# A change to a kernel

A Trainium2 kernel in raw Bass. Each change is traced through the code before it is run; then its result is given, and at the end why.

## The inputs

From the reference program:

~~~python
kernel_name = 'mk_lm_tower_d1_tok_ids1024_r4_02018a'
~~~

The reference program's inputs, by name, type and shape:

~~~text
x: int32 [2, 1024]
L0_tok_W: float32 [50257, 256]
L0_attn_Wqkv_w: float32 [768, 256]
L0_attn_Wqkv_b: float32 [768]
L0_attn_out_w: float32 [256, 256]
L0_attn_out_b: float32 [256]
L0_ffn_w1: float32 [8, 256, 1024]
L0_ffn_w2: float32 [8, 1024, 256]
~~~

## The kernel

This version passes the check below. Parts that the changes do not touch are left out, as marked.

~~~python
from contextlib import ExitStack
import concourse.bass as bass
from concourse import mybir
ACT = mybir.ActivationFunctionType
ALU = mybir.AluOpType
AX = mybir.AxisListType
F32 = mybir.dt.float32
BF16 = mybir.dt.bfloat16
I32 = mybir.dt.int32
P = 128
B = 2
S = 1024
D = 256
HD = 16
NEXP = 8
ROUNDS = 3
HG = 4
GROUPS = D // (HD * HG)
GW = HD * HG
BG = B * GROUPS
STEPS = ROUNDS * BG
TB = S // P
NT = B * TB
KS = 96
KM = 99
EPS = 1e-5
KEY_SCALE = HD ** -0.5
NEG = -10000.0
ROW_LOW = -3.0e38
NAT = []
for _i in range(TB):
    for _c in range(1 if _i < 4 else 2):
        _w = P * (_i + 1) if _i < 4 else (512 if _c == 0 else P * (_i - 3))
        _nh = 4 if _w == 128 else 2 if _w == 256 else 1
        for _h in range(0, HG, _nh):
            NAT.append((_i, _c, list(range(_h, _h + _nh)), 512 * _c, _w, _i < 4 or _c == 1))
NN = len(NAT)
QUADS = []
for _t in range(2):
    for _j in range(4 * (_t + 1)):
        _k = max(0, _j - 4 * _t)
        QUADS.append((_t, _j, 512 - P * _k, P * _k, _j >= 4 * _t))
NQ = len(QUADS)
def head_chunks(w):
    if w > 256:
        return [[0], [1], [2], [3]], 512
    return [[0, 1], [2, 3]], w
CHUNKS_TO = [0]
MASKS_TO = [0]
for _q in QUADS:
    CHUNKS_TO.append(CHUNKS_TO[-1] + len(head_chunks(_q[2])[0]))
    MASKS_TO.append(MASKS_TO[-1] + _q[4])
NC, NM = CHUNKS_TO[-1], MASKS_TO[-1]
RING3 = 3
ORDER = """
    A A
    B B A A B B V
    B A A B max1 V A B B A copy1
    B ctx0 A B A V ctx1
    B A A B V hi A
    B B V B A A rest B V copy0 A A
# ... lines 62 to 69 left out
def plan_step():
    plan, a, v = [], 0, -2
    chunks = iter([("st", qd, c) for qd in range(NQ) for c in range(len(head_chunks(QUADS[qd][2])[0]))])
    for word in ORDER.split():
        if word == "A":
            plan.append(("nat", a))
            a += 1
        elif word == "B":
            plan.append(next(chunks))
        elif word == "V":
            plan.append(("pv", v))
            v += 1
        elif word[-1].isdigit():
            plan.append((word[:-1], int(word[-1])))
        else:
            plan.append((word,))
    return plan
PLAN = plan_step()
NAT_HALF = sum(c[0] < 4 for c in NAT)
def plan_experts():
    order = [("turn", 2), ("turn", 3), ("mul", 2), ("turn", 4), ("mul", 3)]
    for e in range(5, NEXP):
        order += [("turn", e), ("mul", e - 1)]
    order.append(("mul", NEXP - 1))
    plan, c = [], 0
    for kind, e in order:
        for part in range(4):
            plan.append((kind, e, part))
            if order.index((kind, e)) >= 6:
                more = min(NN - c, 1 if kind == "turn" else 2)
                plan += [("nat", k) for k in range(c, c + more)]
                c += more
    plan += [("nat", k) for k in range(c, NN)]
    plan.insert(plan.index(("mul", NEXP - 1, 2)), ("max",))
    return plan
EXPERT_PLAN = plan_experts()
TAIL = [("out", a) for a in range(4)]
TAIL_AT = dict(zip((14, 19, 24, 29), range(len(TAIL))))
TAIL_FIRST = len(TAIL)
TAIL += [("norm", 0), ("norm", 1), ("norm", 2), ("norm", 3), ("ffn", 0), ("out", 4), ("out", 5),
         ("ffn", 1), ("out", 6), ("out", 7), ("ffn", 2), ("ffn", 3),
         ("norm", 4), ("norm", 5), ("ffn", 4), ("ffn", 5), ("norm", 6), ("norm", 7), ("ffn", 6), ("ffn", 7)]
TAIL_BANK = [3 + u % 3 if u < TAIL_FIRST else (3, 4, 5, 0, 1, 2)[(u - TAIL_FIRST) % 6] for u in range(len(TAIL))]
TAIL_BY_ACT = [kind == "norm" for u, (kind, _) in enumerate(TAIL)]
PIECES_Q = (0, 1, 2, 0, 1, 0)
PIECES_K = (0, 0, 0, 1, 1, 2)
LOADS = len(PIECES_Q) + len(PIECES_K) + 1
CWRITES = 8
QWRITES = 4
PROJ_WRITES = 48
WBASE = PROJ_WRITES // 3 * 16
def wait_alone(eng, sem, value, tally):
    eng.wait_ge(sem, value)
    eng.sem_inc(tally, 1)
class Step:
    def __init__(self, i, off):
        self.i, self.off = i, off
        self.n = 3 * i + off
        self.u = off % 3
        self.q = i + off // 3
    def bank(self, per_step, k):
        return (per_step * self.off + k) % RING3
    def add(self, d):
        return Step(self.i, self.off + d)
def over_steps(step):
    for n in range(STEPS):
        step(Step(0, n), has_ctx=n > 0, has_split=0 < n <= STEPS - BG, has_next=n < STEPS - 1)
def layer(nc, x, tok_w, wqkv, bqkv, out_w, out_b, w1, w2, out):
    with ExitStack() as ctx:
        def sb(name, shape, dt):
            return ctx.enter_context(nc.sbuf_tensor(name, shape, dt))
        def sem(name):
            return ctx.enter_context(nc.semaphore(name))
        q_d = nc.dram_tensor("q_parts", [BG, 3, 2, GW, 512], BF16, kind="Internal").ap()
        k_d = nc.dram_tensor("k_parts", [BG, 3, GW, S], BF16, kind="Internal").ap()
        v_d = nc.dram_tensor("v_ones", [BG, P, TB, 2 * GW], F32, kind="Internal").ap()
        ps = ctx.enter_context(nc.psum_tensor("ps", [P, 8, 512], F32))
        ST_BANK, NAT_BANK, PV_BANK, MISC_BANK = 0, 3, 6, 7
        W_BANK = (MISC_BANK, PV_BANK)
# ... lines 149 to 160 left out
        idx_f = sb("idx_f", [NT, P], F32)
        idx = sb("idx", [P, NT], I32)
        bias_row = sb("bias_row", [4, P], F32)
        bias_p = sb("bias_p", [4, P], F32)
        identf = sb("identf", [P, P], F32)
        identb = sb("identb", [P, P], BF16)
        mask_l = sb("mask_l", [P, P], BF16)
        mask_r = sb("mask_r", [P, P], BF16)
        stats = sb("stats", [P, NT, 6], F32)
        mv = sb("mv", [P, NT, 2], F32)
        var = sb("var", [P, NT], F32)
        std = sb("std", [P, NT], F32)
        rstd = sb("rstd", [P, NT], F32)
        hn = sb("hn", [P, 4, D], F32)
        vt = sb("vt", [P, 4, GROUPS, HG, 2, HD], F32)
        w12 = sb("w12", [P, 2, D], F32)
        work = sb("work", [P, 12288], F32)
        qst = sb("qst", [P, 3, HG * S], BF16)
        kst = sb("kst", [P, 3, HG * S], BF16)
        vst = sb("vst", [P, 3, TB, HG, 2 * HD], F32)
        mx = sb("mx", [P, HG, TB, 2], F32)
        negm = sb("negm", [P, 2, HG * 4], F32)
        mrest = sb("mrest", [P, 2, HG * 4], F32)
        msp = sb("msp", [P, 2, 3, HG * 4], BF16)
        mrow = sb("mrow", [48, 2, P], BF16)
        cT = sb("cT", [P, 2, 16, 32], F32)
        rden = sb("rden", [P, 2, 16], F32)
# ... lines 188 to 194 left out
        w1T = work[:, 8192:12288].rearrange("p (u k n) -> p u k n", u=2, k=8)
# ... lines 196 to 203 left out
        consts, ones_set = sem("consts"), sem("ones_set")
# ... lines 205 to 219 left out
        w_turned, w_evac = sem("w_turned"), sem("w_evac")
        w_mul, w_acc = sem("w_mul"), sem("w_acc")
        stack_in = [sem(f"stack_in{u}") for u in range(3)]
        max_in = [sem(f"max_in{T}") for T in range(2)]
        scratch = [sem(f"scratch{u}") for u in range(3)]
        nat_ready, nat_used = sem("nat_ready"), sem("nat_used")
        max_neg, max_split = sem("max_neg"), sem("max_split")
        max_turned, max_rows = sem("max_turned"), sem("max_rows")
        st_ready, exp_done, mask_done, prob_used = (sem("st_ready"), sem("exp_done"),
                                                    sem("mask_done"), sem("prob_used"))
        pv_copied = sem("pv_copied")
        ctx_turned, den_ready, ctx_ready = sem("ctx_turned"), sem("den_ready"), sem("ctx_ready")
        split_act, split_pool = sem("split_act"), sem("split_pool")
# ... lines 233 to 236 left out
        pool_tally, pe_tally = sem("pool_tally"), sem("pe_tally")
# ... lines 238 to 245 left out
        RING = 6
        def norm_ahead(kind, a, c):
            if kind == "turn" and a == 0:
                return 0
            return c + 1 if kind == "qk" and a == 0 and c < 3 else None
        by_dve = [j[0] == "v" for j in jobs]
        def copied(e, k):
            if by_dve[k]:
                e.wait_ge(job_dve, sum(by_dve[:k + 1]))
            else:
                e.wait_ge(job_act, k + 1 - sum(by_dve[:k + 1]))
        def tail_read(e, u):
            if TAIL_BY_ACT[u]:
                e.wait_ge(tail_act, sum(TAIL_BY_ACT[:u + 1]))
            else:
                e.wait_ge(tail_dve, u + 1 - sum(TAIL_BY_ACT[:u + 1]))
        block = ctx.enter_context(nc.Block())
        @block.sync
        def _(sp):
# ... lines 265 to 300 left out
            def max_to_stack(s, T):
                sp.wait_ge(max_rows, 2 * s.n + T + 1)
                for a in range(3):
                    dst = qst[KS + a:KS + a + 1, s.u, 2048 * T:2048 * (T + 1)].rearrange("p (r t) -> p r t", t=P)
                    sp.dma_start(dst, mrow[16 * a:16 * a + 16, T, :]).then_inc(max_in[T], 16)
# ... lines 306 to 314 left out
            def step(s, has_ctx, has_split, has_next, has_load=True):
                max_to_stack(s, 1)
                if has_load:
                    if has_ctx:
                        sp.wait_ge(prob_used, NQ * s.n)
                        sp.wait_ge(scratch[s.u], WBASE + 16 * CWRITES * (s.q - 1))
                    load(s.add(2))
                if has_ctx:
                    c = s.add(-1)
                    at = c.n % BG
                    if not has_split:
                        sp.wait_ge(scratch[c.u], WBASE + 16 * CWRITES * c.q)
                        context_out(c)
                if has_split:
                    sp.wait_ge(q_rows, 2 * c.n + 4)
                    for a in range(HG):
                        sp.dma_start(q_d[at].rearrange("x T (d h) t -> h (T d) x t", h=HG)[a],
                                     qT[32 * a:32 * a + 32]).then_inc(scratch[c.u], 16)
                    sp.sem_inc(scratch[c.u], 16 * (CWRITES - QWRITES))
                if has_next:
                    max_to_stack(s.add(1), 0)
# ... lines 336 to 340 left out
            for n in range(STEPS):
                step(Step(0, n), has_ctx=n > 0, has_split=0 < n <= STEPS - BG, has_next=n < STEPS - 1,
                     has_load=n < STEPS - 2)
            sp.wait_ge(scratch[(STEPS - 1) % 3], WBASE + 16 * CWRITES * ((STEPS - 1) // 3))
            context_out(Step(0, STEPS - 1))
            for a in range(NT // 2):
# ... lines 347 to 351 left out
        def _(pool):
            count = [0]
            def link(ins):
                count[0] += 1
                ins.then_inc(pchain, 1)
                pool.wait_ge(pchain, count[0])
            link(pool.memset(identf[:], 0.0))
            pool.affine_select(out=identf[:], in_=identf[:], compare_op=ALU.not_equal, fill=1.0,
                               base=0, pattern=[[-1, P]], channel_multiplier=1).then_inc(consts, 1)
            pool.wait_ge(consts, 1)
            pool.tensor_copy(identb[:], identf[:]).then_inc(consts, 1)
            link(pool.memset(mask_l[:], 0.0))
            pool.affine_select(out=mask_l[:], in_=mask_l[:], compare_op=ALU.not_equal, fill=125.0,
                               base=0, pattern=[[-1, P]], channel_multiplier=1).then_inc(consts, 1)
            link(pool.memset(mask_r[:], 0.0))
            pool.affine_select(out=mask_r[:], in_=mask_r[:], compare_op=ALU.is_ge, fill=NEG / 125.0,
                               base=0, pattern=[[-1, P]], channel_multiplier=1).then_inc(consts, 1)
            pool.memset(vt[:], 1.0).then_inc(consts, 1)
            pool.wait_ge(idx_ready, 1)
            for k in range(NT):
                pool.indirect_dma_start(
                    out=h[:, k, :], out_offset=None, in_=tok_w,
                    in_offset=bass.IndirectOffsetOnAxis(ap=idx[:, k:k + 1], axis=0)).then_inc(gathered[k // 4], 16)
            def load_w1(e):
                if e >= 4:
                    pool.wait_ge(w_turned, 4 * (e - 1))
                pool.dma_start(w1b[:, e % 2], w1[e].rearrange("(k p) n -> p k n", p=P)).then_inc(w1_loaded[e % 2], 16)
            def load_w2(e):
                if e >= 4:
                    pool.wait_ge(w_mul, e - 1)
                pool.dma_start(w2b[:, e % 2], w2[e].rearrange("(k p) n -> p k n", p=P)).then_inc(w2_loaded[e % 2], 16)
            pool.wait_ge(w_mul, 2)
            for e in range(2, 4):
                load_w1(e)
                load_w2(e)
            pool.wait_ge(consts, 5)
            for u in range(2):
                pool.memset(kst[KS:KM, u, :], 1.0).then_inc(ones_set, 1)
                pool.wait_ge(ones_set, u + 1)
            pool.wait_ge(hn_ready, 4)
            pool.wait_ge(in_b, 16 * 2)
            pool.tensor_tensor(h[:], h[:], bias_o[:].unsqueeze(1).broadcast_to([P, NT, D]),
                               ALU.add).then_inc(h_biased, 1)
            pool.wait_ge(h_biased, 1)
            for r in range(4):
                pool.wait_ge(part_out[r], 16 * 8)
            pool.memset(kst[KS:KM, 2, :], 1.0).then_inc(ones_set, 1)
            pool.wait_ge(ones_set, 3)
            load_w1(4)
            for e in range(5, NEXP):
                load_w1(e)
                load_w2(e - 1)
            load_w2(NEXP - 1)
            def split_max(s, T):
                done = 8 * s.n + 4 * T
                wait_alone(pool, max_neg, 2 * s.n + T + 1, pool_tally)
                if not (isinstance(s.n, int) and s.n == 0):
                    wait_alone(pool, max_turned, 2 * s.n + T - 1, pool_tally)
                pool.tensor_copy(msp[:, T, 0, :], negm[:, T]).then_inc(max_split, 1)
                wait_alone(pool, max_split, done + 1, pool_tally)
                pool.tensor_tensor(mrest[:, T], negm[:, T], msp[:, T, 0, :], ALU.subtract).then_inc(max_split, 1)
                wait_alone(pool, max_split, done + 2, pool_tally)
                pool.tensor_copy(msp[:, T, 1, :], mrest[:, T]).then_inc(max_split, 1)
                wait_alone(pool, max_split, done + 3, pool_tally)
                pool.tensor_tensor(msp[:, T, 2, :], mrest[:, T], msp[:, T, 1, :], ALU.subtract).then_inc(max_split, 1)
            def step(s, has_ctx, has_split, has_next):
                c = s.add(-1)
                for what, *at in PLAN:
                    if what == "parts" and has_next:
                        split_max(s.add(1), at[0])
                    if what == "st" and QUADS[at[0]][4] and at[1] == len(head_chunks(QUADS[at[0]][2])[0]) - 1:
                        qd = at[0]
                        pitch = head_chunks(QUADS[qd][2])[1]
                        wait_alone(pool, exp_done, NC * s.n + CHUNKS_TO[qd + 1], pool_tally)
                        v = prob[:, qd % 3, 0:HG * pitch].rearrange("p (h c) -> p h c", c=pitch)[:, :, 0:P]
                        pool.affine_select(out=v, in_=v, compare_op=ALU.is_ge, fill=0.0, base=0,
                                           pattern=[[0, HG], [1, P]], channel_multiplier=-1).then_inc(mask_done, 1)
                    if what == "rest" and has_split:
                        wait_alone(pool, split_act, 2 * c.n + 1, pool_tally)
                        pool.tensor_tensor(crest[:], cn[:], qn[:, 0], ALU.subtract).then_inc(split_pool, 1)
                    if what == "low" and has_split:
                        wait_alone(pool, split_act, 2 * c.n + 2, pool_tally)
                        wait_alone(pool, q_rows, 2 * c.n + 2, pool_tally)
                        pool.tensor_tensor(qn[:, 2], crest[:], qn[:, 1], ALU.subtract).then_inc(split_pool, 1)
            split_max(Step(0, 0), 0)
            split_max(Step(0, 0), 1)
            over_steps(step)
        @block.scalar
        def _(act):
            for e in range(2):
                act.dma_start(w1b[:, e], w1[e].rearrange("(k p) n -> p k n", p=P)).then_inc(w_first[e], 16)
                act.wait_ge(in_w, 16 * 10)
                act.dma_start(w2b[:, e], w2[e].rearrange("(k p) n -> p k n", p=P)).then_inc(w_second[e], 16)
            def w_copies(e, r):
                for k in range(4):
                    act.wait_ge(w_turned, 4 * e + k + 1)
                    act.copy(w1T[:, r, 2 * k:2 * k + 2, :].rearrange("p a n -> p (a n)"),
                             ps[:, (4 * e + k) % 3, :]).then_inc(w_evac, 1)
            def make_mid(x_n):
                act.wait_ge(x_rest, x_n + 1)
                act.copy(parts[x_n % 4][:, 1, :], rs[:, x_n % 3, :]).then_inc(x_mid, 1)
            act.wait_ge(bias_ready, 1)
            x_n = 0
            for k, (kind, a, c) in enumerate(jobs):
# ... lines 456 to 464 left out
                if not by_dve[k]:
                    act.wait_ge(job_done, k + 1)
                    bank = ps[:, k % RING, :]
                    if kind == "qk":
                        if x_n >= 3:
                            act.wait_ge(x_rest, x_n - 2)
                        act.activation(xs[:, x_n % 3, :], bank, ACT.Identity, bias=bias_qk[:, a:a + 1],
                                       scale=1.0 if a < 2 else KEY_SCALE).then_inc(job_act, 1)
                    elif kind == "wqkv":
                        w = 512 if c == 0 else 256
                        act.copy(wT[:, a, 512 * c:512 * c + w], bank[:, 0:w]).then_inc(job_act, 1)
                    elif kind == "wo":
                        act.copy(woT[:].rearrange("p k n -> p (k n)"), bank).then_inc(job_act, 1)
                    else:
                        act.copy(xT[:, :, 256 * a:256 * a + 256],
                                 bank.rearrange("p (k n) -> p k n", k=2)).then_inc(job_act, 1)
                if kind == "qk":
                    copied(act, k)
                    if x_n >= 4:
                        act.wait_ge(part_out[x_n % 4], 32 * (x_n // 4))
                    act.copy(parts[x_n % 4][:, 0, :], xs[:, x_n % 3, :]).then_inc(x_hi, 1)
                    if a >= 1:
                        make_mid(x_n - 1)
                    x_n += 1
                if kind == "v" and a % 2 == 0:
                    make_mid(x_n - 1)
            for e in range(2, NEXP):
                w_copies(e, e % 2)
            def tail_roots(n, count):
                act.wait_ge(e_var, n + count)
                act.activation(std[:, 4 * n:4 * (n + count)], var[:, 4 * n:4 * (n + count)],
                               ACT.Sqrt).then_inc(e_std, count)
            def copy_max(s, T):
                act.wait_ge(max_turned, 2 * s.n + T + 1)
                if not (isinstance(s.n, int) and s.n == 0):
                    act.wait_ge(max_in[T], 48 * s.n)
                act.copy(mrow[:, T, :], misc_bf[0:48, 0:P]).then_inc(max_rows, 1)
            def exps(s, qd, ci):
                w = QUADS[qd][2]
                chunks, pitch = head_chunks(w)
                if ci == 0 and not (isinstance(s.n, int) and NQ * s.n + qd < 3):
                    act.wait_ge(prob_used, NQ * s.n + qd - 2)
                ch, n = CHUNKS_TO[qd] + ci, len(chunks[ci])
                act.wait_ge(st_ready, NC * s.n + ch + 1)
                src = ps[:, ST_BANK + s.bank(NC, ch), 0:n * w].rearrange("p (h c) -> p h c", c=w)
                first = chunks[ci][0] * pitch
                dst = prob[:, qd % 3, first:first + n * pitch].rearrange("p (h c) -> p h c", c=pitch)[:, :, 0:w]
                act.activation(dst, src, ACT.Exp).then_inc(exp_done, 1)
            def step(s, has_ctx, has_split, has_next):
                c = s.add(-1)
                for what, *at in PLAN:
                    if what == "st":
                        exps(s, *at)
                    if what == "hi" and has_split:
                        act.wait_ge(ctx_ready, 2 * c.n + 2)
                        act.wait_ge(q_rows, 2 * c.n + 1)
                        act.copy(qn[:, 0], cn[:]).then_inc(split_act, 1)
                    if what == "mid" and has_split:
                        act.wait_ge(split_pool, 2 * c.n + 1)
                        act.copy(qn[:, 1], crest[:]).then_inc(split_act, 1)
                    if what == "max" and at[0] == 0 and has_next:
                        copy_max(s.add(1), 0)
                    if what == "max" and at[0] == 1:
                        copy_max(s, 1)
            copy_max(Step(0, 0), 0)
            over_steps(step)
            tail_roots(0, 2)
            for u in range(TAIL_FIRST, len(TAIL)):
                kind, a = TAIL[u]
                if (kind, a) in (("norm", 4), ("norm", 6)):
                    tail_roots(a // 2, 1)
                if TAIL_BY_ACT[u]:
                    act.wait_ge(tail_done, u + 1)
                    act.copy(xT[:, :, 256 * a:256 * a + 256],
                             ps[:, TAIL_BANK[u], :].rearrange("p (k n) -> p k n", k=2)).then_inc(tail_act, 1)
        @block.vector
        def _(dve):
            count = [0]
            def link(ins):
                count[0] += 1
                ins.then_inc(dchain, 1)
                dve.wait_ge(dchain, count[0])
            def norm_stats(n, ready):
                for k in range(4 * n, 4 * n + 4):
                    last = dve.bn_stats(stats[:, k, :], h[:, k, :])
                link(last)
                for k in range(4 * n, 4 * n + 4):
                    last = dve.bn_aggr(mv[:, k, :], stats[:, k, :])
                link(last)
                dve.tensor_scalar_add(var[:, 4 * n:4 * n + 4], mv[:, 4 * n:4 * n + 4, 1], EPS).then_inc(ready, 1)
            def normalise(n, root, dst):
                dve.wait_ge(root, n + 1)
                link(dve.reciprocal(rstd[:, 4 * n:4 * n + 4], std[:, 4 * n:4 * n + 4]))
                for k in range(4 * n, 4 * n + 4):
                    last = dve.tensor_scalar(dst[:, k % dst.shape[1], :], h[:, k, :], mv[:, k, 0:1], rstd[:, k:k + 1],
                                             ALU.subtract, ALU.mult)
                return last
# ... lines 562 to 564 left out
            dve.tensor_copy(bias_p[:].rearrange("m (g d h) -> m g d h", d=HD, h=HG),
                            bias_row[:].rearrange("m (g h d) -> m g d h", h=HG, d=HD)).then_inc(rows_ready, 1)
            dve.wait_ge(rows_turned, 1)
            dve.tensor_copy(idx[:], misc[:, 0:NT]).then_inc(idx_ready, 1)
# ... lines 569 to 574 left out
            def make_rest(x_n):
                dve.wait_ge(x_hi, x_n + 1)
                if x_n >= 3:
                    dve.wait_ge(x_lo, x_n - 2)
                dve.tensor_tensor(rs[:, x_n % 3, :], xs[:, x_n % 3, :], parts[x_n % 4][:, 0, :],
                                  ALU.subtract).then_inc(x_rest, 1)
            def make_low(x_n):
                dve.wait_ge(x_mid, x_n + 1)
                dve.tensor_tensor(parts[x_n % 4][:, 2, :], rs[:, x_n % 3, :], parts[x_n % 4][:, 1, :],
                                  ALU.subtract).then_inc(x_lo, 1)
            def w_add(e, r, first=False):
                dve.wait_ge(w_mul, e + 1)
                if not first:
                    dve.wait_ge(w_acc, e)
                dve.tensor_tensor(w12[:], w12[:], ps[:, W_BANK[r], :].rearrange("p (m n) -> p m n", m=2), ALU.add).then_inc(w_acc, 1)
            x_n = 0
            for k, (kind, a, c) in enumerate(jobs):
                n = norm_ahead(kind, a, c)
                if n is not None:
                    dve.wait_ge(gathered[n], 64)
                    norm_stats(n, var_ready)
                    if n >= 1:
                        dve.wait_ge(job_done, jobs.index(("turn", 2 * n - 1, 0)) + 1)
                    normalise(n, std_ready, hn).then_inc(hn_ready, 1)
                if kind == "turn" and a == 0:
# ... lines 600 to 606 left out
                if kind == "v":
                    if a % 2 == 0:
                        make_low(x_n - 1)
                    dve.wait_ge(job_done, k + 1)
                    for r in range(2):
                        blk = 2 * a + r
                        if blk < 4:
                            dve.wait_ge(consts, 5)
                        else:
                            dve.wait_ge(vt_out[blk % 4], 16 * (blk // 4))
                        last = dve.tensor_tensor(
                            vt[:, blk % 4, :, :, 0, :],
                            ps[:, k % RING, 256 * r:256 * r + 256].rearrange("p (g h d) -> p g h d", g=GROUPS, h=HG),
                            bias_v[:].rearrange("p (g h d) -> p g h d", g=GROUPS, h=HG), ALU.add)
                    last.then_inc(job_dve, 1)
            def row_max(s, c):
                i, half, heads, k0, w, diag = NAT[c]
                dve.wait_ge(nat_ready, NN * s.n + c + 1)
                if c == 0 and not (isinstance(s.n, int) and s.n == 0):
                    dve.wait_ge(max_neg, 2 * s.n)
                src = ps[:, NAT_BANK + s.bank(NN, c), 0:w * len(heads)].rearrange("p (h c) -> p h c", c=w)
                dve.tensor_reduce(mx[:, heads[0]:heads[-1] + 1, i, half], src, AX.X, ALU.max).then_inc(nat_used, 1)
            def finish_max(s, T):
                dve.wait_ge(nat_used, NN * s.n + (NN if T else NAT_HALF))
                if not (isinstance(s.n, int) and s.n == 0):
                    dve.wait_ge(max_split, 8 * s.n + 4 * T - 4)
                dve.tensor_reduce(negm[:, T].rearrange("p (h i) -> p h i", h=HG), mx[:, :, 4 * T:4 * T + 4, :],
                                  AX.X, ALU.max, negate=True).then_inc(max_neg, 1)
            def turn_context(s, T):
                dve.wait_ge(prob_used, NQ * s.n + (4 if T == 0 else NQ))
                if not (isinstance(s.n, int) and s.n == 0):
                    dve.wait_ge(ctx_ready, 2 * s.n)
                dve.transpose(cT[:, T].rearrange("p k c -> p (k c)"), ps[:, PV_BANK, :]).then_inc(pv_copied, 1)
            def divide(s, T, split):
                dve.wait_ge(pv_copied, 2 * s.n + T + 1)
                dve.reciprocal(rden[:, T], cT[:, T, :, HD]).then_inc(den_ready, 1)
                dve.wait_ge(den_ready, 2 * s.n + T + 1)
                if T == 0 and split:
                    dve.wait_ge(q_rows, 2 * s.n + 2)
                elif T == 0:
                    dve.wait_ge(q_rows, 2 * (STEPS - BG) + 2)
                    if not (isinstance(s.n, int) and s.n == STEPS - BG):
                        dve.wait_ge(ctx_turned, s.n - (STEPS - BG))
                dve.tensor_tensor(cn[:, :, T, :], cT[:, T, :, 0:HD], rden[:, T].unsqueeze(2).broadcast_to([P, 16, HD]),
                                  ALU.mult).then_inc(ctx_ready, 1)
            def turn_parts(s, lo):
                if lo:
                    dve.wait_ge(split_pool, 2 * s.n + 2)
                    dve.transpose(qT[:, 2], qn[:, 2].rearrange("p k T d -> p (k T d)")).then_inc(q_rows, 1)
                    return
                dve.wait_ge(split_act, 2 * s.n + 2)
                p = s.add(-1)
                dve.wait_ge(scratch[p.u], WBASE + 16 * CWRITES * (p.q + 1))
                dve.transpose(qT[:, 0:2].rearrange("p a t -> p (a t)"),
                              qn[:, 0:2].rearrange("p a k T d -> p (a k T d)")).then_inc(q_rows, 1)
            def turn_last(s):
                dve.wait_ge(ctx_ready, 2 * s.n + 2)
                p = s.add(-1)
                dve.wait_ge(scratch[p.u], WBASE + 16 * CWRITES * (p.q + 1))
                dve.transpose(ctxT[:], cn[:].rearrange("p k T d -> p (k T d)")).then_inc(ctx_turned, 1)
            def tail_unit(u):
                kind, a = TAIL[u]
                if TAIL_BY_ACT[u]:
                    return
                bank = ps[:, TAIL_BANK[u], :].rearrange("p (k n) -> p k n", k=2)
                dve.wait_ge(tail_done, u + 1)
                dve.tensor_tensor(h[:, 2 * a:2 * a + 2, :], h[:, 2 * a:2 * a + 2, :], bank, ALU.add).then_inc(tail_dve, 1)
                if kind == "out":
                    tail_read(dve, u)
                    for k in range(2 * a, 2 * a + 2):
                        last = dve.bn_stats(stats[:, k, :], h[:, k, :])
                    link(last)
                    for k in range(2 * a, 2 * a + 2):
                        last = dve.bn_aggr(mv[:, k, :], stats[:, k, :])
                    link(last)
                    if a % 2 == 1:
                        n = a // 2
                        dve.tensor_scalar_add(var[:, 4 * n:4 * n + 4], mv[:, 4 * n:4 * n + 4, 1], EPS).then_inc(e_var, 1)
            def tail_norm(n):
                normalise(n, e_std, hn2).then_inc(e_hn, 1)
            def step(s, has_ctx, has_split, has_next):
                for what, *at in PLAN:
                    if what == "nat" and not has_next:
                        if at[0] == 0:
                            dve.wait_ge(h_biased, 1)
                        if at[0] in TAIL_AT:
                            tail_unit(TAIL_AT[at[0]])
                    if what == "nat" and has_next:
                        row_max(s.add(1), at[0])
                        if at[0] in (NAT_HALF - 1, NN - 1):
                            finish_max(s.add(1), at[0] // (NN - 1))
                    if what == "copy" and (at[0] == 0 or has_ctx):
                        turn_context(s if at[0] == 0 else s.add(-1), at[0])
                    if what == "ctx" and has_ctx:
                        divide(s.add(-1), at[0], has_split)
                    if what == "qt" and has_split:
                        turn_parts(s.add(-1), at[0])
                    if what == "qt" and at[0] == 0 and has_ctx and not has_split:
                        turn_last(s.add(-1))
            for what, at, *part in [u for u in EXPERT_PLAN if u[0] != "max"]:
                if what == "nat":
                    row_max(Step(0, 0), at)
                    if at in (NAT_HALF - 1, NN - 1):
                        finish_max(Step(0, 0), at // (NN - 1))
                if what == "mul" and part[0] == 3:
                    w_add(at, at % 2)
            over_steps(step)
            last_step = Step(0, STEPS - 1)
            divide(last_step, 0, False)
            tail_norm(0)
# ... lines 717 to 725 left out
        def _(pe):
            pe.wait_ge(consts, 1)
            pe.wait_ge(rows_ready, 2)
            pe.transpose(misc[:, 0:NT], idx_f[:], identf[0:NT, 0:NT])
            pe.transpose(misc[:, NT:NT + 4], bias_p[:], identf[0:4, 0:4]).then_inc(rows_turned, 1)
            def turn_w(e, part):
                r = e % 2
                if part == 0:
                    if e < 2:
                        pe.wait_ge(w_first[r], 16)
                    else:
                        pe.wait_ge(w1_loaded[r], 16 * (e // 2))
                if 4 * e + part >= 3:
                    pe.wait_ge(w_evac, 4 * e + part - 2)
                for k in range(2 * part, 2 * part + 2):
                    for kc in range(2):
                        at = 256 * (k % 2) + P * kc
                        last = pe.transpose(ps[:, (4 * e + part) % 3, at:at + P],
                                            w1b[:, r, kc, P * k:P * (k + 1)], identf[:])
                last.then_inc(w_turned, 1)
            def mul_w(e, part):
                r, m, half = e % 2, part // 2, part % 2
                if part == 0:
# ... lines 749 to 801 left out
                last.then_inc(job_done, 1)
            for k in range(len(jobs) - RING, len(jobs)):
                copied(pe, k)
            def row_scores(s, c):
                i, half, heads, k0, w, diag = NAT[c]
                if not (isinstance(s.n, int) and NN * s.n + c < 3):
                    pe.wait_ge(nat_used, NN * s.n + c - 2)
                for x_h, a in enumerate(heads):
                    q0 = 2048 * (i // 4) + 512 * a + P * (i % 4)
                    o = ps[:, NAT_BANK + s.bank(NN, c), x_h * w:(x_h + 1) * w]
                    last = pe.matmul(o, qst[0:KS, s.u, q0:q0 + P],
                                     kst[0:KS, s.u, S * a + k0:S * a + k0 + w], start=True, stop=not diag)
                    if diag:
                        last = pe.matmul(o[:, w - P:w], mask_l[:], mask_r[:], start=False, stop=True)
                last.then_inc(nat_ready, 1)
            def key_scores(s, qd, ci):
                T, j, w, off, diag = QUADS[qd]
                chunks, pitch = head_chunks(w)
                ch = CHUNKS_TO[qd] + ci
                if j == 0 and ci == 0:
                    pe.wait_ge(max_in[T], 48 * (s.n + 1))
                if not (isinstance(s.n, int) and NC * s.n + ch < 3):
                    pe.wait_ge(exp_done, NC * s.n + ch - 2)
                for x_h, a in enumerate(chunks[ci]):
                    t0 = 2048 * T + 512 * a + off
                    last = pe.matmul(ps[:, ST_BANK + s.bank(NC, ch), x_h * w:(x_h + 1) * w],
                                     kst[0:KM, s.u, S * a + P * j:S * a + P * (j + 1)],
                                     qst[0:KM, s.u, t0:t0 + w], start=True, stop=True)
                last.then_inc(st_ready, 1)
# ... lines 831 to 842 left out
            def turn_max(s, T):
                wait_alone(pe, max_split, 8 * s.n + 4 * T + 4, pe_tally)
                pe.transpose(misc_bf[0:48, 0:P], msp[:, T].rearrange("p a r -> p (a r)"), identb[:]).then_inc(max_turned, 1)
            def tail_unit(u):
                kind, a = TAIL[u]
                bank = ps[:, TAIL_BANK[u], :]
                before = [v for v in range(u) if TAIL_BANK[v] == TAIL_BANK[u]]
                if before:
                    tail_read(pe, before[-1])
                elif u < TAIL_FIRST:
                    pe.wait_ge(nat_used, NN * STEPS)
                if kind == "norm":
                    pe.wait_ge(e_hn, a // 2 + 1)
                    for kc in range(2):
                        for r in range(2):
                            last = pe.transpose(bank[:, 256 * kc + P * r:256 * kc + P * (r + 1)],
                                                hn2[:, 2 * a + r, kc * P:(kc + 1) * P], identf[:])
                else:
                    if kind == "ffn":
                        tail_read(pe, TAIL.index(("norm", a)))
                    else:
                        for u, count in enumerate((7, 7, 6) if a < 4 else (8, 8, 8)):
                            pe.wait_ge(scratch[u], WBASE + 16 * CWRITES * count)
                    w = woT if kind == "out" else w12
                    for r in range(2):
                        k = 2 * a + r
                        for kc in range(2):
                            last = pe.matmul(bank[:, D * r:D * (r + 1)], xT[:, kc, k * P:(k + 1) * P], w[:, kc, :],
                                             start=(kc == 0), stop=(kc == 1))
                last.then_inc(tail_done, 1)
            def step(s, has_ctx, has_split, has_next):
                nxt, c = s.add(1), s.add(-1)
                for what, *at in PLAN:
                    if what == "nat" and not has_next and at[0] in TAIL_AT:
                        tail_unit(TAIL_AT[at[0]])
                    if what == "nat" and has_next:
                        if at[0] == 0:
                            pe.wait_ge(stack_in[nxt.u], 16 * LOADS * (nxt.q + 1))
                        row_scores(nxt, at[0])
                    if what == "st":
                        key_scores(s, *at)
                    if what == "pv" and (at[0] >= 0 or has_ctx):
                        values(*((s, at[0]) if at[0] >= 0 else (c, NQ + at[0])))
                    if what == "max" and at[0] == 0 and has_next:
                        pe.wait_ge(max_rows, 2 * s.n + 2)
                        turn_max(nxt, 0)
                    if what == "max" and at[0] == 1:
                        pe.wait_ge(max_rows, 2 * s.n + 1)
                        turn_max(s, 1)
            pe.wait_ge(consts, 5)
            for what, *at in EXPERT_PLAN:
                if what == "turn":
                    turn_w(*at)
                if what == "mul":
                    mul_w(*at)
                if what == "nat":
# ... lines 899 to 901 left out
                if what == "max":
                    pe.wait_ge(w_acc, NEXP - 1)
                    turn_max(Step(0, 0), 0)
            pe.wait_ge(ones_set, 3)
            pe.wait_ge(w_evac, 4 * NEXP)
            pe.wait_ge(w_acc, NEXP)
            over_steps(step)
            last_step = Step(0, STEPS - 1)
# ... lines 910 to 913 left out
def kernel(**inputs):
# ... lines 915 to 921 left out
    for name in names:
        a = np.ascontiguousarray(inputs[name])
        arrays[f"in_{name}"] = a
        args.append(nc.dram_tensor(f"in_{name}", a.shape, mybir.dt.from_np(a.dtype), kind="ExternalInput").ap())
    args.append(nc.dram_tensor("out", (B, S, D), F32, kind="ExternalOutput").ap())
# ... lines 927 to 929 left out
~~~

## The check

Each version is built for the chip and then run in the instruction-level simulator with its race detector on. The run must end, and the outputs must be finite and agree with the reference within bounds. A version can fail by a data race, a semaphore race, a deadlock, NaN or inf, wrong values, a read of memory that it has not written, or a refusal by the build. The simulator fills memory that was never written with NaN and refuses most reads of bytes that still belong to an earlier tile.

## Change 1, to the kernel above

~~~diff
--- before.py
+++ after.py
@@ -27,14 +27,21 @@
 KEY_SCALE = HD ** -0.5
 NEG = -10000.0
 ROW_LOW = -3.0e38
-NAT = []
-for _i in range(TB):
-    for _c in range(1 if _i < 4 else 2):
-        _w = P * (_i + 1) if _i < 4 else (512 if _c == 0 else P * (_i - 3))
-        _nh = 4 if _w == 128 else 2 if _w == 256 else 1
-        for _h in range(0, HG, _nh):
-            NAT.append((_i, _c, list(range(_h, _h + _nh)), 512 * _c, _w, _i < 4 or _c == 1))
+def row_units(i):
+    units = []
+    for c, w in ((0, min(P * i, 512)), (1, P * i - 512)):
+        if w > 0:
+            nh = 4 if w == 128 else 2 if w == 256 else 1
+            units += [(i, c, list(range(h, h + nh)), 512 * c, w, False) for h in range(0, HG, nh)]
+    return units
+def diagonal(i):
+    return (i, 2, list(range(HG)), P * i, P, True)
+NAT = [diagonal(0), diagonal(1)] + row_units(1) + [diagonal(2), diagonal(3)] + row_units(2) + row_units(3)
+for _i in (4, 6):
+    NAT += [diagonal(_i)] + row_units(_i) + [diagonal(_i + 1)] + row_units(_i + 1)
 NN = len(NAT)
+ND = sum(c[5] for c in NAT)
+DIAG_TO = [sum(c[5] for c in NAT[:k]) for k in range(NN + 1)]
 QUADS = []
 for _t in range(2):
     for _j in range(4 * (_t + 1)):
@@ -52,6 +59,9 @@
     MASKS_TO.append(MASKS_TO[-1] + _q[4])
 NC, NM = CHUNKS_TO[-1], MASKS_TO[-1]
 RING3 = 3
+NAT_HALF = sum(c[0] < 4 for c in NAT)
+DIAG_AT = {min(k + 6, NAT_HALF - 1 if k < NAT_HALF else NN): k for k in range(NN) if NAT[k][5]}
+FIRST_ROWS = next(k for k in range(NN) if not NAT[k][5])
 ORDER = """
     A A
     B B A A B B V
@@ -85,7 +95,6 @@
             plan.append((word,))
     return plan
 PLAN = plan_step()
-NAT_HALF = sum(c[0] < 4 for c in NAT)
 def plan_experts():
     order = [("turn", 2), ("turn", 3), ("mul", 2), ("turn", 4), ("mul", 3)]
     for e in range(5, NEXP):
@@ -100,7 +109,7 @@
                 plan += [("nat", k) for k in range(c, c + more)]
                 c += more
     plan += [("nat", k) for k in range(c, NN)]
-    plan.insert(plan.index(("mul", NEXP - 1, 2)), ("max",))
+    plan.insert(plan.index(("mul", NEXP - 1, 2)), ("max", 0))
     return plan
 EXPERT_PLAN = plan_experts()
 TAIL = [("out", a) for a in range(4)]
@@ -164,8 +173,7 @@
         bias_p = sb("bias_p", [4, P], F32)
         identf = sb("identf", [P, P], F32)
         identb = sb("identb", [P, P], BF16)
-        mask_l = sb("mask_l", [P, P], BF16)
-        mask_r = sb("mask_r", [P, P], BF16)
+        dg = sb("dg", [P, 4, HG, P], F32)
         stats = sb("stats", [P, NT, 6], F32)
         mv = sb("mv", [P, NT, 2], F32)
         var = sb("var", [P, NT], F32)
@@ -178,7 +186,7 @@
         qst = sb("qst", [P, 3, HG * S], BF16)
         kst = sb("kst", [P, 3, HG * S], BF16)
         vst = sb("vst", [P, 3, TB, HG, 2 * HD], F32)
-        mx = sb("mx", [P, HG, TB, 2], F32)
+        mx = sb("mx", [P, HG, TB, 3], F32)
         negm = sb("negm", [P, 2, HG * 4], F32)
         mrest = sb("mrest", [P, 2, HG * 4], F32)
         msp = sb("msp", [P, 2, 3, HG * 4], BF16)
@@ -223,6 +231,8 @@
         max_in = [sem(f"max_in{T}") for T in range(2)]
         scratch = [sem(f"scratch{u}") for u in range(3)]
         nat_ready, nat_used = sem("nat_ready"), sem("nat_used")
+        diag_copied, diag_masked = sem("diag_copied"), sem("diag_masked")
+        diag_max = sem("diag_max")
         max_neg, max_split = sem("max_neg"), sem("max_split")
         max_turned, max_rows = sem("max_turned"), sem("max_rows")
         st_ready, exp_done, mask_done, prob_used = (sem("st_ready"), sem("exp_done"),
@@ -360,12 +370,6 @@
                                base=0, pattern=[[-1, P]], channel_multiplier=1).then_inc(consts, 1)
             pool.wait_ge(consts, 1)
             pool.tensor_copy(identb[:], identf[:]).then_inc(consts, 1)
-            link(pool.memset(mask_l[:], 0.0))
-            pool.affine_select(out=mask_l[:], in_=mask_l[:], compare_op=ALU.not_equal, fill=125.0,
-                               base=0, pattern=[[-1, P]], channel_multiplier=1).then_inc(consts, 1)
-            link(pool.memset(mask_r[:], 0.0))
-            pool.affine_select(out=mask_r[:], in_=mask_r[:], compare_op=ALU.is_ge, fill=NEG / 125.0,
-                               base=0, pattern=[[-1, P]], channel_multiplier=1).then_inc(consts, 1)
             pool.memset(vt[:], 1.0).then_inc(consts, 1)
             pool.wait_ge(idx_ready, 1)
             for k in range(NT):
@@ -384,7 +388,7 @@
             for e in range(2, 4):
                 load_w1(e)
                 load_w2(e)
-            pool.wait_ge(consts, 5)
+            pool.wait_ge(consts, 3)
             for u in range(2):
                 pool.memset(kst[KS:KM, u, :], 1.0).then_inc(ones_set, 1)
                 pool.wait_ge(ones_set, u + 1)
@@ -397,11 +401,6 @@
                 pool.wait_ge(part_out[r], 16 * 8)
             pool.memset(kst[KS:KM, 2, :], 1.0).then_inc(ones_set, 1)
             pool.wait_ge(ones_set, 3)
-            load_w1(4)
-            for e in range(5, NEXP):
-                load_w1(e)
-                load_w2(e - 1)
-            load_w2(NEXP - 1)
             def split_max(s, T):
                 done = 8 * s.n + 4 * T
                 wait_alone(pool, max_neg, 2 * s.n + T + 1, pool_tally)
@@ -414,9 +413,16 @@
                 pool.tensor_copy(msp[:, T, 1, :], mrest[:, T]).then_inc(max_split, 1)
                 wait_alone(pool, max_split, done + 3, pool_tally)
                 pool.tensor_tensor(msp[:, T, 2, :], mrest[:, T], msp[:, T, 1, :], ALU.subtract).then_inc(max_split, 1)
+            def mask_diagonal(s, c):
+                d = DIAG_TO[c]
+                wait_alone(pool, diag_copied, ND * s.n + d + 1, pool_tally)
+                pool.affine_select(out=dg[:, d % 4], in_=dg[:, d % 4], compare_op=ALU.is_ge, fill=NEG, base=0,
+                                   pattern=[[0, HG], [-1, P]], channel_multiplier=1).then_inc(diag_masked, 1)
             def step(s, has_ctx, has_split, has_next):
                 c = s.add(-1)
                 for what, *at in PLAN:
+                    if what == "nat" and has_next and NAT[at[0]][5]:
+                        mask_diagonal(s.add(1), at[0])
                     if what == "parts" and has_next:
                         split_max(s.add(1), at[0])
                     if what == "st" and QUADS[at[0]][4] and at[1] == len(head_chunks(QUADS[at[0]][2])[0]) - 1:
@@ -433,7 +439,15 @@
                         wait_alone(pool, split_act, 2 * c.n + 2, pool_tally)
                         wait_alone(pool, q_rows, 2 * c.n + 2, pool_tally)
                         pool.tensor_tensor(qn[:, 2], crest[:], qn[:, 1], ALU.subtract).then_inc(split_pool, 1)
-            split_max(Step(0, 0), 0)
+            for what, at, *part in EXPERT_PLAN:
+                if what == "turn" and part[0] == 3 and at in range(2, NEXP - 2):
+                    load_w1(at + 2)
+                if what == "mul" and part[0] == 3 and at in range(2, NEXP - 2):
+                    load_w2(at + 2)
+                if what == "nat" and NAT[at][5]:
+                    mask_diagonal(Step(0, 0), at)
+                if what == "max":
+                    split_max(Step(0, 0), 0)
             split_max(Step(0, 0), 1)
             over_steps(step)
         @block.scalar
@@ -442,11 +456,13 @@
                 act.dma_start(w1b[:, e], w1[e].rearrange("(k p) n -> p k n", p=P)).then_inc(w_first[e], 16)
                 act.wait_ge(in_w, 16 * 10)
                 act.dma_start(w2b[:, e], w2[e].rearrange("(k p) n -> p k n", p=P)).then_inc(w_second[e], 16)
+            def w_copy(e, r, k):
+                act.wait_ge(w_turned, 4 * e + k + 1)
+                act.copy(w1T[:, r, 2 * k:2 * k + 2, :].rearrange("p a n -> p (a n)"),
+                         ps[:, (4 * e + k) % 3, :]).then_inc(w_evac, 1)
             def w_copies(e, r):
                 for k in range(4):
-                    act.wait_ge(w_turned, 4 * e + k + 1)
-                    act.copy(w1T[:, r, 2 * k:2 * k + 2, :].rearrange("p a n -> p (a n)"),
-                             ps[:, (4 * e + k) % 3, :]).then_inc(w_evac, 1)
+                    w_copy(e, r, k)
             def make_mid(x_n):
                 act.wait_ge(x_rest, x_n + 1)
                 act.copy(parts[x_n % 4][:, 1, :], rs[:, x_n % 3, :]).then_inc(x_mid, 1)
@@ -488,8 +504,6 @@
                     x_n += 1
                 if kind == "v" and a % 2 == 0:
                     make_mid(x_n - 1)
-            for e in range(2, NEXP):
-                w_copies(e, e % 2)
             def tail_roots(n, count):
                 act.wait_ge(e_var, n + count)
                 act.activation(std[:, 4 * n:4 * (n + count)], var[:, 4 * n:4 * (n + count)],
@@ -510,9 +524,17 @@
                 first = chunks[ci][0] * pitch
                 dst = prob[:, qd % 3, first:first + n * pitch].rearrange("p (h c) -> p h c", c=pitch)[:, :, 0:w]
                 act.activation(dst, src, ACT.Exp).then_inc(exp_done, 1)
+            def copy_diagonal(s, c):
+                d = DIAG_TO[c]
+                act.wait_ge(nat_ready, NN * s.n + c + 1)
+                if not (isinstance(s.n, int) and ND * s.n + d < 4):
+                    act.wait_ge(diag_max, ND * s.n + d - 3)
+                act.copy(dg[:, d % 4].rearrange("p h c -> p (h c)"), ps[:, NAT_BANK + s.bank(NN, c), :]).then_inc(diag_copied, 1)
             def step(s, has_ctx, has_split, has_next):
                 c = s.add(-1)
                 for what, *at in PLAN:
+                    if what == "nat" and has_next and NAT[at[0]][5]:
+                        copy_diagonal(s.add(1), at[0])
                     if what == "st":
                         exps(s, *at)
                     if what == "hi" and has_split:
@@ -526,6 +548,11 @@
                         copy_max(s.add(1), 0)
                     if what == "max" and at[0] == 1:
                         copy_max(s, 1)
+            for what, at, *part in EXPERT_PLAN:
+                if what == "turn":
+                    w_copy(at, at % 2, part[0])
+                if what == "nat" and NAT[at][5]:
+                    copy_diagonal(Step(0, 0), at)
             copy_max(Step(0, 0), 0)
             over_steps(step)
             tail_roots(0, 2)
@@ -611,7 +638,7 @@
                     for r in range(2):
                         blk = 2 * a + r
                         if blk < 4:
-                            dve.wait_ge(consts, 5)
+                            dve.wait_ge(consts, 3)
                         else:
                             dve.wait_ge(vt_out[blk % 4], 16 * (blk // 4))
                         last = dve.tensor_tensor(
@@ -622,12 +649,24 @@
             def row_max(s, c):
                 i, half, heads, k0, w, diag = NAT[c]
                 dve.wait_ge(nat_ready, NN * s.n + c + 1)
-                if c == 0 and not (isinstance(s.n, int) and s.n == 0):
+                if c == FIRST_ROWS and not (isinstance(s.n, int) and s.n == 0):
                     dve.wait_ge(max_neg, 2 * s.n)
                 src = ps[:, NAT_BANK + s.bank(NN, c), 0:w * len(heads)].rearrange("p (h c) -> p h c", c=w)
                 dve.tensor_reduce(mx[:, heads[0]:heads[-1] + 1, i, half], src, AX.X, ALU.max).then_inc(nat_used, 1)
+            def diagonal_max(s, c):
+                i, d = NAT[c][0], DIAG_TO[c]
+                dve.wait_ge(diag_masked, ND * s.n + d + 1)
+                dve.tensor_reduce(mx[:, :, i, 2], dg[:, d % 4], AX.X, ALU.max).then_inc(diag_max, 1)
+            def rows(s, c):
+                if not NAT[c][5]:
+                    row_max(s, c)
+                if c in DIAG_AT:
+                    diagonal_max(s, DIAG_AT[c])
+                if c in (NAT_HALF - 1, NN - 1):
+                    finish_max(s, c // (NN - 1))
             def finish_max(s, T):
-                dve.wait_ge(nat_used, NN * s.n + (NN if T else NAT_HALF))
+                dve.wait_ge(nat_used, (NN - ND) * s.n + (NN - ND if T else NAT_HALF - DIAG_TO[NAT_HALF]))
+                dve.wait_ge(diag_max, ND * s.n + (ND if T else DIAG_TO[NAT_HALF]))
                 if not (isinstance(s.n, int) and s.n == 0):
                     dve.wait_ge(max_split, 8 * s.n + 4 * T - 4)
                 dve.tensor_reduce(negm[:, T].rearrange("p (h i) -> p h i", h=HG), mx[:, :, 4 * T:4 * T + 4, :],
@@ -692,22 +731,16 @@
                         if at[0] in TAIL_AT:
                             tail_unit(TAIL_AT[at[0]])
                     if what == "nat" and has_next:
-                        row_max(s.add(1), at[0])
-                        if at[0] in (NAT_HALF - 1, NN - 1):
-                            finish_max(s.add(1), at[0] // (NN - 1))
-                    if what == "copy" and (at[0] == 0 or has_ctx):
-                        turn_context(s if at[0] == 0 else s.add(-1), at[0])
+                        rows(s.add(1), at[0])
                     if what == "ctx" and has_ctx:
                         divide(s.add(-1), at[0], has_split)
                     if what == "qt" and has_split:
                         turn_parts(s.add(-1), at[0])
                     if what == "qt" and at[0] == 0 and has_ctx and not has_split:
                         turn_last(s.add(-1))
-            for what, at, *part in [u for u in EXPERT_PLAN if u[0] != "max"]:
+            for what, at, *part in EXPERT_PLAN:
                 if what == "nat":
-                    row_max(Step(0, 0), at)
-                    if at in (NAT_HALF - 1, NN - 1):
-                        finish_max(Step(0, 0), at // (NN - 1))
+                    rows(Step(0, 0), at)
                 if what == "mul" and part[0] == 3:
                     w_add(at, at % 2)
             over_steps(step)
@@ -805,14 +838,16 @@
             def row_scores(s, c):
                 i, half, heads, k0, w, diag = NAT[c]
                 if not (isinstance(s.n, int) and NN * s.n + c < 3):
-                    pe.wait_ge(nat_used, NN * s.n + c - 2)
+                    p, back = (s.n, c - 3) if c >= 3 else (s.n - 1, NN + c - 3)
+                    if NAT[back][5]:
+                        pe.wait_ge(diag_copied, ND * p + DIAG_TO[back + 1])
+                    else:
+                        pe.wait_ge(nat_used, (NN - ND) * p + back + 1 - DIAG_TO[back + 1])
                 for x_h, a in enumerate(heads):
                     q0 = 2048 * (i // 4) + 512 * a + P * (i % 4)
                     o = ps[:, NAT_BANK + s.bank(NN, c), x_h * w:(x_h + 1) * w]
                     last = pe.matmul(o, qst[0:KS, s.u, q0:q0 + P],
-                                     kst[0:KS, s.u, S * a + k0:S * a + k0 + w], start=True, stop=not diag)
-                    if diag:
-                        last = pe.matmul(o[:, w - P:w], mask_l[:], mask_r[:], start=False, stop=True)
+                                     kst[0:KS, s.u, S * a + k0:S * a + k0 + w], start=True, stop=True)
                 last.then_inc(nat_ready, 1)
             def key_scores(s, qd, ci):
                 T, j, w, off, diag = QUADS[qd]
@@ -850,7 +885,8 @@
                 if before:
                     tail_read(pe, before[-1])
                 elif u < TAIL_FIRST:
-                    pe.wait_ge(nat_used, NN * STEPS)
+                    pe.wait_ge(nat_used, (NN - ND) * STEPS)
+                    pe.wait_ge(diag_copied, ND * STEPS)
                 if kind == "norm":
                     pe.wait_ge(e_hn, a // 2 + 1)
                     for kc in range(2):
@@ -889,7 +925,7 @@
                     if what == "max" and at[0] == 1:
                         pe.wait_ge(max_rows, 2 * s.n + 1)
                         turn_max(s, 1)
-            pe.wait_ge(consts, 5)
+            pe.wait_ge(consts, 3)
             for what, *at in EXPERT_PLAN:
                 if what == "turn":
                     turn_w(*at)
~~~

### Trace

1. The hunks in order.
 - Top: `NAT` is rebuilt from `diagonal` and `row_units`; `ND`, `DIAG_TO`, `DIAG_AT`, `FIRST_ROWS` are new and `NAT_HALF` moves up.
 - `plan_experts`: `("max",)` becomes `("max", 0)`.
 - SBUF: `mask_l` and `mask_r` go, `dg` [P,4,4,128] F32 comes, and the last dim of `mx` grows from 2 to 3.
 - Semaphores `diag_copied`, `diag_masked`, `diag_max` are added.
 - Pool: mask building is removed; `consts` waits go from 5 to 3; expert loads move into an `EXPERT_PLAN` loop; `mask_diagonal` is added.
 - ACT: `w_copy` is split out, `copy_diagonal` is added, and an `EXPERT_PLAN` loop replaces the block of `w_copies`.
 - DVE: `row_max` is gated by `FIRST_ROWS`; `diagonal_max` and `rows` are new; `finish_max` has new counts; the step loses the `copy` branch that called `turn_context`.
 - PE: `row_scores` waits on `diag_copied` or `nat_used` and drops the mask matmul; the tail waits and the `consts` wait change.

2. Do the `NAT` sizes still fit the `A` words of `ORDER`? First half: diag 0, 1 at 0, 1; row 1 at 2; diag 2, 3 at 3, 4; row 2 (w=256) at 5, 6; row 3 (w=384) at 7..10. `NAT_HALF` = 11. Second half: diag 4 at 11, rows 12..15; diag 5 at 16, rows 17..21; diag 6 at 22, rows 23..28; diag 7 at 29, rows 30..37. `NN` = 38 and `ND` = 8. The old list gives 1+2+4+4+5+6+8+8 = 38 with 11 in the first half. The plan stays aligned.

3. Does `DIAG_AT` lose a diagonal through equal keys? 0→6, 1→7, 3→9, 4→min(10,10)=10, 11→17, 16→22, 22→28, 29→35. All eight keys differ and each lies before its half's `finish_max` at 10 or 37.

4. `consts`: Pool now increments three times: `affine_select` of `identf`, `tensor_copy` to `identb`, memset of `vt`. The printed waits of 3 match, and no printed reader of the masks survives.

5. New operands. `copy_diagonal` is ACT reading one PSUM bank, 4 x 128 = 512 fp32, into SBUF. `mask_diagonal` is Pool in place on SBUF, so Pool does not touch PSUM, as the Trainium skill's page on PSUM requires. `diagonal_max` is a DVE reduce from SBUF. Space grows by 8192 + 128 - 512 = 7808 bytes per partition; the total cannot be formed from the printed declarations.
 The selected predicate is p - c >= 0, with `NEG` filled otherwise, which is the causal side for rows on partitions.

6. Are `mx` slots never written by a unit read by `finish_max`? For i=0 halves 0 and 1 have no unit. Their initial fill would be in lines not shown (`ROW_LOW` exists for it), so this rests open and is no finding.

7. Is a slot of `dg` overwritten early? ACT at d waits `diag_max >= 8n + d - 3`, which for d=4 is 1, the DVE reduce of d=0, emitted at c=6. Unit c=11 carries d=4. Pool waits `diag_copied >= 8n+d+1`, DVE waits `diag_masked >= 8n+d+1`. The chain ACT, Pool, DVE, ACT is complete.

8. Is the PSUM bank of a diagonal safe? For c=3 the predecessor is 0, a diagonal, so PE waits `diag_copied >= DIAG_TO[1]` = 1. For c=5 it is 2, a row, so `nat_used >= 3 - DIAG_TO[3]` = 1. For n=1, c=0: back = 35, p=0, `nat_used >= 36 - 8` = 28, the number of rows through unit 35. These agree with the order in which ACT and DVE increment.

9. Does `mx` of one step get overwritten before the earlier `finish_max` reads it? `FIRST_ROWS` = 2 waits `max_neg >= 2n`; the first `diagonal_max` comes at c=6, later in DVE order. Closed by that wait.

10. Expert phase order. Pool at turn 2 part 3 does `load_w1(4)`, waiting `w_turned >= 12`; at turn 3 `load_w1(5)` waits 16; at mul 2 `load_w2(4)` waits `w_mul >= 3`. PE reaches each from loads already issued. Score units: 4 + 8 + 4 + 8 + 4 + 8 by the end of mul 6, then 2 in mul 7 part 0, so all 38 precede `("max", 0)`. Pool's `split_max(Step(0,0),0)` there waits `max_neg >= 1`, which DVE gives at c=10. PE's `turn_max` waits `w_acc >= 7`: DVE gives `w_add(6)` after mul 6. No cycle is found here.

11. Now the removed DVE lines: `if what == "copy" and (at[0] == 0 or has_ctx): turn_context(...)`. `turn_context` carried the waits `prob_used >= NQ*n + 4` (or `NQ`) and `ctx_ready`, and it transposed the PV bank into `cT` with `.then_inc(pv_copied, 1)`. Did another branch take it over? `ORDER` still has the words `copy1` and `copy0` with no hunk changing them. The new `rows`, the ACT step with `copy_diagonal`, and the Pool step contain no write of `cT` and no increment of `pv_copied`. The hunk header, 22 lines to 16, agrees with five lines gone for one at that spot and four for two in the loop below, so the removal is real.

12. Could an unshown line supply it? Lines 717 to 725 come after `over_steps(step)` on DVE's own stream, so they cannot release an earlier DVE wait. `values` is partly left out on PE, but the wait it would have to meet counts exactly one increment per `turn_context`: `dve.wait_ge(pv_copied, 2 * s.n + T + 1)`. An increment there as well would have let `divide` pass before `cT` was written in the earlier version.

13. First trips. n=0: `has_ctx` is false, so DVE runs the `nat` words for step 1 and meets no `ctx`. n=1: at `ctx0`, `has_ctx` is true and `divide(Step(0,0), 0, ...)` waits `pv_copied >= 1`. The value is 0. DVE stops there with an in-order queue, so the remaining `row_max` never run. PE then starves on `nat_used`, ACT and Pool on their own inputs, and SP never gets `q_rows` or the later context. `out` is never finished. PE may stop even earlier if `values` waits for the bank to be copied.

14. Could a race or NaN show before? `cT` is read only by `divide`, after the wait that never clears, so no unwritten read is reached. Steps 7 to 9 show the new buffers ordered up to that point. A refusal for space is a competitor, and 7808 bytes cannot be judged.

15. Weighing: the missing `turn_context` stops DVE in step 1 on every schedule; the items left open are only possible faults. The forecast is a hang on `pv_copied`.

Verdict before the run: it deadlocks (chance of passing: 2 in 100).

### Result

The version deadlocked.

~~~text
DeadlockException: Deadlock detected!
simulate(): machine quiescent with 54 timeline(s) still parked — deadlock:
  core 0 I-10047: parked on SemWait { wait: SyncWait { sync_type: semaphore, id: 167, ant_name: Some("pv_copied"), wait_mode: sem_ge_imm, wait_value: Some(1), wait_reg: None }, receive_overhead_ns: 29 }
  core 0 I-1112: parked on SemWait { wait: SyncWait { sync_type: semaphore, id: 156, ant_name: Some("diag_copied"), wait_mode: sem_ge_imm, wait_value: Some(15), wait_reg: None }, receive_overhead_ns: 8 }
  core 0 I-205: parked on SemWait { wait: SyncWait { sync_type: semaphore, id: 162, ant_name: Some("max_rows"), wait_mode: s
~~~

## Trying a fix

Steps 11 to 13 found this fault. The message's `pv_copied` with `wait_value: Some(1)` is the wait of `divide` at n=0, T=0; the deleted `turn_context` call held its only printed increment. The entries `diag_copied` 15 and `max_rows` are other parked timelines; the message is cut there.

~~~diff
--- before.py
+++ after.py
@@ -733,4 +733,6 @@
                     if what == "nat" and has_next:
                         rows(s.add(1), at[0])
+                    if what == "copy" and (at[0] == 0 or has_ctx):
+                        turn_context(s if at[0] == 0 else s.add(-1), at[0])
                     if what == "ctx" and has_ctx:
                         divide(s.add(-1), at[0], has_split)
~~~

The restored branch writes `cT` and gives `pv_copied` one increment per half before each `divide`, in the order that `ORDER` already has, while `rows` and the diagonal path stay. It adds no semaphore and no space. The remaining risk is a fault hidden behind the hang: the fill of `mx` in left-out lines, or the new waits between ACT, Pool and DVE in later steps. The counts recounted in steps 7 to 9 make a pass likely. Chance of passing: 90 in 100.

The patched version passed the check.

The pass confirms that restoring `turn_context` cures the deadlock; the patched version was not run on a chip. It gives up no part of the change and adds no order beyond what the kernel had.

The cause's "is the wait of `divide` at n=0, T=0" is false: printed `divide` for n=0 comes in step 1, which DVE had not reached. The forecast's "before each `divide`" rests on left-out lines for the last step's second half.

## Why change 1 failed

The rule comes from the code: a wait needs its increments. Before the change, the `copy` branch of the DVE step supplied one for each half except the second half of the last step, which is left to lines not printed, and wrote `cT` with it.

Who waits first is inferred. The `diag_copied` count fits 8 + 6 + 1, the wait of `mask_diagonal` for diagonal 6 of the next step, issued while step 0 runs; `row_scores` has a wait of 8 + 7 for the same diagonal, in the same step. DVE needs all eight diagonals and the rows after them to leave step 0, and in step 0 it meets no `divide`. The parked waiter is likely PE in `values`, left out, before the PV bank is reused. With PE stopped, no further scores reach ACT, Pool and DVE. Even without that wait, `divide` in step 1 would stop.

The Trainium skill's page on hangs lists unsatisfiable semaphore waits as a cause, so a chip would hang too (not run).

The trace in hindsight. The forecast of a deadlock was right; step 11 decided it. Step 13 is false in placing the stop at `divide` in step 1, and so in having PE starve behind a DVE that had already stopped there, and step 15 in "stops DVE in step 1 on every schedule": the message puts the stop in step 0, likely at PE in `values`, a branch that step 13 mentioned but could not see. Step 10 is false in "4 + 8 + 4 + 8 + 4 + 8 by the end of mul 6" and "all 38 precede": it is 8 + 4 + 8 + 4 + 8 = 32, then two parts of 2, so 36 precede `("max", 0)`.

Step 12 partly rested on left-out lines. The patched version's pass settles the open doubts of steps 6 and 14, the `mx` fill and the space, for the check.

To carry over. When a change moves work between engines and rewrites a dispatch loop, list every branch the hunk drops and check that each semaphore it incremented still has a producer for the waits that remain.
